# A change to a kernel

A Trainium2 kernel in raw Bass. Each change is traced through the code before it is run; then its result is given, and at the end why.

## The inputs

From the reference program:

~~~python
kernel_name = 'mk_gnn_resnorm_d4_gnn_r32_1e757e'
~~~

The reference program's inputs, by name, type and shape:

~~~text
x: float32 [50000, 256]
src: int32 [25000]
dst: int32 [25000]
edge_attr_256: float32 [25000, 256]
L0_gnn_Wq: float32 [256, 256]
L0_gnn_Wk: float32 [256, 256]
L0_gnn_Wv: float32 [256, 256]
L1_gnn_W1: float32 [256, 256]
L1_gnn_b1: float32 [256]
L1_gnn_W2: float32 [256, 256]
L1_gnn_b2: float32 [256]
L1_gnn_eps: float32 []
L1_gnn_gamma: float32 [256]
L1_gnn_beta: float32 [256]
L2_gnn_W: float32 [256, 256]
L2_gnn_att_src: float32 [8, 32]
L2_gnn_att_dst: float32 [8, 32]
L2_gnn_bias: float32 [256]
L2_gnn_ln_w: float32 [256]
L2_gnn_ln_b: float32 [256]
L3_gnn_Wq: float32 [256, 256]
L3_gnn_bq: float32 [256]
L3_gnn_Wk: float32 [256, 256]
L3_gnn_bk: float32 [256]
L3_gnn_Wv: float32 [256, 256]
L3_gnn_bv: float32 [256]
L3_gnn_We: float32 [256, 256]
L3_gnn_Ws: float32 [256, 256]
L3_gnn_bs: float32 [256]
~~~

## The kernel

This version passes the check below. Parts that the changes do not touch are left out, as marked.

~~~python
from contextlib import ExitStack
import concourse.bass as bass
from concourse import mybir
F32 = mybir.dt.float32
BF16 = mybir.dt.bfloat16
I32 = mybir.dt.int32
ALU = mybir.AluOpType
ACT = mybir.ActivationFunctionType
AX = mybir.AxisListType
P = 128
D = 256
H = 8
C = D // H
KC = D // P
# ... lines 15 to 31 left out
GU = 8
# ... lines 33 to 38 left out
GC = P // HI
# ... lines 40 to 57 left out
        def at(lag):
            return (None, unroll, s - lag) if 0 <= s - lag < total else None
# ... lines 60 to 71 left out
    top = ExitStack()
    with top:
        _build(nc, a, out, top)
def _build(nc, a, out, top):
    def dram(name, shape, dt=F32):
        return nc.dram_tensor(name, shape, dt).ap()
    def keep(name, shape, dt=F32):
        return top.enter_context(nc.sbuf_tensor(name, shape, dt))
# ... lines 80 to 92 left out
    ident = keep("ident", [P, P])
    iota = keep("iota", [P, P])
    eps_ln = keep("eps_ln", [P, 1])
    edge_rows = keep("edge_rows", [P, EC, 2], I32)
    first_row = keep("first_row", [1, HI * LO], I32)
    first_col = keep("first_col", [WB, 4], I32)
# ... lines 99 to 106 stand in the diff
    w3_kv = keep("w3_kv", [P, KC, 2 * D])
    w3_q = keep("w3_q", [P, KC, D])
# ... lines 109 to 115 stand in the diff
    BV = len(split_biases)
    LOADS = 11 + len(rows) + 2
    bias3 = keep("bias3", [P, BV * D], BF16)
# ... lines 119 to 124 stand in the diff
            def sb(name, shape, dt=F32):
                return ctx.enter_context(nc.sbuf_tensor(f"{tag}_{name}", shape, dt))
            def ps(name, banks=1):
                shape = [P, 512] if banks == 1 else [P, banks, 512]
                return ctx.enter_context(nc.psum_tensor(f"{tag}_{name}", shape, F32))
            def sem(name):
                used.append(nc.alloc_semaphore(f"{tag}_{name}"))
                return used[-1]
# ... lines 133 to 155 left out
    def row(ap, n, parts=P):
        return bass.AP(ap.tensor, ap.offset, [[0, parts], [1, n]])
# ... lines 158 to 329 left out
    def norm_buffers(sb, sem, tag):
        t = {"rows": sb(tag + "_rows", [P, 4, 2, D]), "parts": sb(tag + "_parts", [P, 4, 2, 6]),
             "moments": sb(tag + "_moments", [P, 4, 2, 2])}
        for name in ("dev", "rstd", "shift"):
            t[name] = sb(f"{tag}_{name}", [P, 4, 2])
        for name in ("filled", "measured", "merged", "rooted", "inverted", "shifted", "normed"):
            t[name] = sem(f"{tag}_{name}")
        return t
    def norm_measure(ve, t, u):
        ve.wait_ge(t["filled"], num(u) + 1)
        for h in range(2):
            last = nc.vector.bn_stats(t["parts"][:, ring(u, 4), h, :], t["rows"][:, ring(u, 4), h, :])
        last.then_inc(t["measured"], 1)
    def norm_merge(ve, t, u, spare):
        gate(ve, spare, t["measured"], num(u) + 1)
        for h in range(2):
            last = nc.vector.bn_aggr(t["moments"][:, ring(u, 4), h, :], t["parts"][:, ring(u, 4), h, :])
        last.then_inc(t["merged"], 1)
    def norm_root(act, t, u):
        act.wait_ge(t["merged"], num(u) + 1)
        nc.scalar.activation(t["dev"][:, ring(u, 4), :], t["moments"][:, ring(u, 4), :, 1], ACT.Sqrt,
                             bias=eps_ln[:, :]).then_inc(t["rooted"], 1)
    def norm_invert(ve, t, u):
        ve.wait_ge(t["rooted"], num(u) + 1)
        nc.vector.reciprocal(t["rstd"][:, ring(u, 4), :], t["dev"][:, ring(u, 4), :]).then_inc(t["inverted"], 1)
    def norm_shift(ve, t, u):
# ... lines 356 to 361 stand in the diff
            last = nc.scalar.activation(to[:, h, :], t["rows"][:, ring(u, 4), h, :], ACT.Identity,
                                        bias=t["shift"][:, ring(u, 4), h:h + 1], scale=t["rstd"][:, ring(u, 4), h:h + 1])
        last.then_inc(t["normed"], 1)
    def load_unit(sp, u, to, table, arrived, rows_of_last=P):
        if rows_of_last < P and is_last(u, UNITS):
            sp.dma_start(to[0:rows_of_last, 0, :], table[(TILES - 2) * P:N, :]).then_inc(arrived, 16)
# ... lines 368 to 381 left out
    def in_halves(bank):
        return bank[:, :].rearrange("p (h w) -> p h w", h=2)
    def both(row):
        return row[:, :].unsqueeze(1).to_broadcast([P, 2, D])
    def layer0(sb, ps, sem, sems, block):
# ... lines 387 to 401 left out
        qs = sb("qs", [P, 2, D])
# ... lines 403 to 405 left out
        xin = sb("xin", [P, 8, 2, D])
# ... lines 407 to 412 left out
        t_ps, q_ps = ps("t_ps"), ps("q_ps")
        kv_ps = [ps(f"kv_ps{k}") for k in range(2)]
        agg = [ps(f"agg{k}", 2) for k in range(2)]
# ... lines 416 to 422 left out
        hot_ready, summed, eps_added, inverse, divided, spare_ve = (sem("hot_ready"), sem("summed"), sem("eps_added"),
                                                                    sem("inverse"), sem("divided"), sem("spare_ve"))
# ... lines 425 to 590 left out
                        link(nc.vector.tensor_tensor(b3[:, 0:D], b3[:, 0:D], rows["L2_gnn_ln_b"][0:3, :], ALU.subtract))
# ... lines 592 to 702 left out
                                nc.vector.tensor_tensor(ln["rows"][:, u % 4, :, :], mean_msg[:, u % 2, :, :], xin[:, u % 8, :, :], ALU.add)\
# ... lines 704 to 710 left out
    def nodes1(sb, ps, sem, sems, block, att_own):
        xin = sb("xin", [P, 8, 2, D])
        cur = sb("cur", [P, 4, 2], I32)
        near_rows = sb("near_rows", [P, 4, 2, D])
# ... lines 715 to 725 left out
        inner = norm_buffers(sb, sem, "inner")
        outer = norm_buffers(sb, sem, "outer")
        agg_ps, zT_ps, hid_ps, xT_ps, h_ps = ps("agg"), ps("zT_ps"), ps("hid_ps"), ps("xT_ps"), ps("h_ps", 2)
# ... lines 729 to 731 left out
        zeroed, index, spare_gp, spare_ve, biased = sem("zeroed"), sem("index"), sem("spare_gp"), sem("spare_ve"), sem("biased")
# ... lines 733 to 738 left out
        with block() as blk:
# ... lines 740 to 777 left out
                        gp.tensor_tensor(xb[:, ring(u, 4), :, :], xin[:, ring(u, 8), :, :], both(rows["L1_gnn_b2"]), ALU.add)\
# ... lines 779 to 784 left out
                        gp.tensor_tensor(x2b[:, ring(u, 4), :, :], x2[:, ring(u, 4), :, :], both(rows["L2_gnn_ln_b"]), ALU.add)\
# ... lines 786 to 808 left out
                        nc.vector.tensor_tensor(inner["rows"][:, ring(u, 4), :, :], out_ps[ring(u, 2)][:, :].rearrange("p (h w) -> p h w", h=2),
                                                xb[:, ring(u, 4), :, :], ALU.add).then_inc(inner["filled"], 1)
# ... lines 811 to 823 left out
                            last = nc.vector.scalar_tensor_tensor(scaled[:, b, h, :], inner["rows"][:, ring(u, 4), h, :],
                                                                  inner["moments"][:, ring(u, 4), h, 0:1], rows["L1_gnn_gamma"][:, :],
                                                                  ALU.subtract, ALU.mult)
# ... lines 827 to 858 left out
                        nc.vector.scalar_tensor_tensor(outer["rows"][:, ring(u, 4), :, :], affine[:, ring(u, 2), :, :], 0.0, xin[:, ring(u, 8), :, :],
                                                       ALU.max, ALU.add).then_inc(outer["filled"], 1)
# ... lines 861 to 929 left out
            def _(act):
                def body(at):
# ... lines 932 to 945 left out
                    if u:
# ... lines 947 to 949 left out
                        for m in range(KC):
                            last = nc.scalar.activation(hid[:, ring(u, 2), m, :], hid_ps[:, m * 2 * P:(m + 1) * 2 * P], ACT.Relu,
                                                        bias=b1[:, m:m + 1])
# ... lines 953 to 985 left out
    def of_group(g):
        return 2 * min(GU, UNITS - GU * g)
    def head_columns(t, n):
        return t[:, 0:n * H].rearrange("p (h w) -> p w h", h=H)
    def spread(row, n):
        return row[0:n, :].unsqueeze(1).to_broadcast([n, 2, P])
    def top_run(g, n, run, of_edges):
        return nc.vector.tensor_tensor_scan(run, fresh[0:n, g, 0:P], of_edges, -BIG, ALU.add, ALU.max)
    def back_over(g, n, to, run):
        return nc.vector.tensor_tensor_scan(to[:, ::-1], fresh[0:n, g, 1:P + 1][:, ::-1], run[:, ::-1], -BIG, ALU.add, ALU.max)
# ... lines 996 to 1002 stand in the diff
        attr = sb("attr", [P, 4, D])
        att_edge = sb("att_edge", [P, 2, 2, P])
        near_score = sb("near_score", [P, P])
        e_row = sb("e_row", [P, 4, D])
        fifth = sb("fifth", [P, 2, P])
        top = sb("top", [P, P])
        total = sb("total", [P, P])
        share = sb("share", [P, 2, P])
        own_first = sb("own_first", [P, 2, P])
        xin = sb("xin", [P, XR, 2, D])
        hin = sb("hin", [P, HR, 2, D])
# ... lines 1014 to 1024 stand in the diff
        e_stored, stored = sems("e_stored", 4), sems("stored", 4)
        zeroed, hot_in, both_turned, both_copied = sem("zeroed"), sems("hot_in", HOT), sem("both_turned"), sem("both_copied")
        e_done, e_copied, near_all, score_summed, fifth_ready = (sem("e_done"), sem("e_copied"), sem("near_all"),
                                                                 sem("score_summed"), sem("fifth_ready"))
        less_ready, exped, share_ready, share_turned, chain = (sem("less_ready"), sem("exped"), sem("share_ready"), sem("share_turned"),
                                                               sem("chain"))
        first_copied, weighed, own_summed, own_done, based, scaled_done, spare_ve = (
            sem("first_copied"), sem("weighed"), sem("own_summed"), sem("own_done"), sem("based"),
            sem("scaled_done"), sem("spare_ve"))
        e_rows = by_chunk(e_d)
        edge_attr = a["edge_attr_256"]
        with block() as blk:
            @blk.gpsimd
            def _(gp):
                def body(s, at):
                    u = at(0)
                    if u is not None:
# ... lines 1042 to 1045 left out
                        for h in range(2):
                            gp.indirect_dma_start(out=near_rows[:, u % NR, h, :], out_offset=None, in_=hh_d,
                                                  in_offset=bass.IndirectOffsetOnAxis(ap=source_row[:, 2 * u + h:2 * u + h + 1], axis=0),
                                                  bounds_check=NPAD - 1, oob_is_err=False).then_inc(near_in[u % NR], 16)
                    u = at(17)
                    if u is not None:
                        gp.wait_ge(own_done, u + 1)
                        gp.wait_ge(x_in[u % XR], u // XR * 16 + 16)
                        gp.tensor_tensor(own[:, u % WR, :, :], own[:, u % WR, :, :], xin[:, u % XR, :, :], ALU.add).then_inc(based, 1)
                run_units(UNITS, 17, body)
            @blk.sync
            def _(sp):
                def body(s, at):
# ... lines 1059 to 1065 stand in the diff
                        if u >= HR:
                            sp.wait_ge(own_done, u - HR + 1)
                        sp.dma_start(hin[:, u % HR, :, :], hh_d[2 * u * P:(2 * u + 2) * P, 0:D].rearrange("(h p) w -> p h w", p=P))\
                          .then_inc(h_in[u % HR], 16)
                        if u >= 4:
                            sp.wait_ge(both_turned, u - 3 + LATER)
                        n = min(P, E - u * P)
                        sp.dma_start(attr[0:n, u % 4, :], edge_attr[u * P:u * P + n, :]).then_inc(attr_in[u % 4], 16)
# ... lines 1074 to 1080 stand in the diff
                    if u is not None:
                        sp.wait_ge(e_copied, u + 1 + LATER)
                        sp.dma_start(e_rows[:, u:u + 1, :].rearrange("p c w -> p (c w)"), e_row[:, u % 4, :]).then_inc(e_stored[u % 4], 16)
                run_units(UNITS, 5 + LATER, body)
# ... lines 1085 to 1087 left out
            def _(pe):
                def body(s, at):
# ... lines 1090 to 1102 left out
                    if u is not None or e is not None:
                        if k >= 1:
                            pe.wait_ge(e_copied, k)
                        if u is not None:
                            pe.wait_ge(hot_in[u % HOT], u // HOT * 16 + 16)
# ... lines 1108 to 1115 left out
                    if u is not None:
                        to = agg[u % 4]
# ... lines 1118 to 1130 stand in the diff
                        if e is not None:
                            for j in range(KC):
# ... lines 1133 to 1139 left out
                    if g is not None and g % GU == 0:
                        g //= GU
                        n = of_group(g) * H
                        pe.wait_ge(share_ready, g + 1)
# ... lines 1144 to 1161 left out
            def _(ve):
                mark, settle = marked(ve, chain)
                def body(s, at):
# ... lines 1165 to 1182 stand in the diff
                        ve.wait_ge(fifth_ready, g + 1)
                        mark(nc.vector.tensor_tensor(score_ps[0:n, 0:2 * P], fifth[0:n, :, :].rearrange("p k e -> p (k e)"),
# ... lines 1185 to 1191 left out
                    if u is not None:
                        w = 2 * u % (2 * GU)
# ... lines 1194 to 1200 stand in the diff
                    g = tops
                    if g is not None:
                        n = of_group(g) * H
                        settle()
# ... lines 1205 to 1214 stand in the diff
                        settle()
                        mark(back_over(g, n, top[0:n, :], score_ps[0:n, 2 * P:3 * P]))
                    g = shares
                    if g is not None:
                        n = of_group(g) * H
                        settle()
# ... lines 1221 to 1227 stand in the diff
                        settle()
                        mark(nc.vector.tensor_tensor(top[0:n, :], top[0:n, :], score_ps[0:n, P:2 * P], ALU.max))
                    g = shares
                    if g is not None:
                        n = of_group(g) * H
                        settle()
# ... lines 1234 to 1240 stand in the diff
                    if g is not None:
                        n = of_group(g) * H
# ... lines 1243 to 1246 left out
                    if g is not None:
                        n = of_group(g) * H
                        settle()
# ... lines 1250 to 1262 stand in the diff
                    if g is not None:
                        n = of_group(g) * H
                        settle()
                        if g:
                            ve.wait_ge(share_turned, g)
                        nc.vector.tensor_tensor(share[0:n, 0, :], score_ps[0:n, 0:P], total[0:n, :], ALU.mult)
# ... lines 1269 to 1283 stand in the diff
                        settle()
                        nc.vector.scalar_tensor_tensor(share[0:n, 1, :], score_ps[0:n, P:2 * P], -1.0, fresh[0:n, g, 0:P],
                                                       ALU.add, ALU.mult).then_inc(share_ready, 1)
                run_units(UNITS, 23, body)
            @blk.scalar
            def _(act):
                def body(s, at):
                    u = at(3)
                    if u is not None:
                        act.wait_ge(near_in[u % NR], u // NR * 32 + 32)
                        if u % GU == GU - 1 or u == UNITS - 1:
                            g, u0 = u // GU, u // GU * GU
# ... lines 1296 to 1303 stand in the diff
                        n = of_group(g) * H
# ... lines 1305 to 1310 left out
                    if u is not None or e is not None:
# ... lines 1312 to 1314 left out
                        of = slice(2 if u is None else 0, 2 if e is None else 4)
                        nc.scalar.activation(turned[:, k % 2, of, :].rearrange("p k e -> p (k e)"), work_ps[:, of.start * P:of.stop * P], ACT.Copy)\
# ... lines 1317 to 1335 stand in the diff
                        if u is not None:
                            if u % GU == 0 and u >= 2 * GU:
                                act.wait_ge(score_summed, u // GU - 1)
                            w, n = 2 * u % (2 * GU), of_group(u // GU)
                            last = nc.scalar.activation(att_edge[:, u // GU % 2, :, 0:n * H].rearrange("p k (h w) -> p w k h", h=H)[:, w:w + 2, :, :],
                                                        work_ps[:, D:D + 4 * H].rearrange("p (w k h) -> p w k h", w=2, k=2), ACT.Copy)
                        if e is not None:
                            if e >= 4:
# ... lines 1344 to 1352 stand in the diff
                        n = of_group(g) * H
# ... lines 1354 to 1356 left out
                    if g is not None and g % GU == 0:
                        g //= GU
                        n = of_group(g) * H
                        act.wait_ge(share_turned, g + 1)
                        if g >= 2:
                            act.wait_ge(own_summed, GU * (g - 1))
# ... lines 1363 to 1369 stand in the diff
                for k in range(4):
                    act.wait_ge(stored[k], 16 * (UNITS // 4))
    def edges3(sb, ps, sem, sems, block):
# ... lines 1373 to 1378 stand in the diff
        prod = sb("prod", [P, 2, D])
        x_ps = [ps(f"x_ps{k}") for k in range(2)]
        q_ps = [ps(f"q_ps{k}") for k in range(2)]
# ... lines 1382 to 1384 left out
        turned, copied, q_done, kv_done, q_biased = sem("turned"), sem("copied"), sem("q_done"), sem("kv_done"), sem("q_biased")
        joined, prodded, dotted = sem("joined"), sem("prodded"), sem("dotted")
        bias_in, kv_biased = sem("bias_in"), sem("kv_biased")
        out_rows = by_chunk(msg3_d)
        e_rows = by_chunk(e_d)
        with block() as blk:
# ... lines 1391 to 1399 left out
            @blk.sync
# ... lines 1401 to 1406 stand in the diff
                        sp.wait_ge(joined, num(c) - 7)
# ... lines 1408 to 1441 left out
            def _(act):
# ... lines 1443 to 1457 left out
                for k in range(8):
# ... lines 1459 to 1465 stand in the diff
                        ve.wait_ge(joined, num(c) + 1)
                        ve.wait_ge(q_biased, num(c) + 1)
# ... lines 1468 to 1472 left out
                    if c:
                        b = ring(c, 2)
# ... lines 1475 to 1481 stand in the diff
                        ve.wait_ge(kv_done, num(c) + 1)
                        nc.vector.tensor_tensor(of_chunk[:, :], of_chunk[:, :], kv_bias[:, :], ALU.add).then_inc(kv_biased, 1)
                    c = at(3)
                    if c:
                        ve.wait_ge(prodded, num(c) + 1)
                        nc.vector.tensor_reduce(kv[:, ring(c, 8), 2 * D:2 * D + H], prod[:, ring(c, 2), :].rearrange("p (h c) -> p h c", h=H),
                                                axis=AX.X, op=ALU.add).then_inc(dotted, 1)
# ... lines 1489 to 1499 left out
    def nodes3(sb, ps, sem, sems, block):
        MR, XR, WR = 24, 8, 6
        xin = sb("xin", [P, XR, 2, D])
# ... lines 1503 to 1505 left out
        top = sb("top", [P, P])
# ... lines 1507 to 1509 left out
        share = sb("share", [P, P])
# ... lines 1511 to 1516 stand in the diff
              "spread": sb("ln_spread", [P, 4, 2]), "back": sb("ln_back", [P, 4, 2]), "rstd": sb("ln_rstd", [P, 4, 2]), "shift": sb("ln_shift", [P, 4, 2])}
        for name in ("measured", "merged", "shifted", "normed"):
            ln[name] = sem("ln_" + name)
        agg = [ps(f"agg{k}") for k in range(4)]
        xT_ps = [ps(f"xT_ps{k}") for k in range(2)]
        score_ps, share_ps = ps("score_ps"), ps("share_ps")
        x_in, msg_in, stored = sems("x_in", XR), [sems(f"msg_in{k}", 2) for k in range(MR)], sems("stored", 4)
        based, small = sem("based"), sem("small")
        hot_ready, weighed, x_turned, x_copied, summed, spare_ve = (sem("hot_ready"), sem("weighed"), sem("x_turned"), sem("x_copied"),
                                                                    sem("summed"), sem("spare_ve"))
        scored, score_turned, less_ready, exped, share_ready, share_turned, chain = (
            sem("scored"), sem("score_turned"), sem("less_ready"), sem("exped"), sem("share_ready"), sem("share_turned"), sem("chain"))
        def group_at(at):
            return lambda lag: at(lag) // GU if at(lag) is not None and at(lag) % GU == 0 else None
        with block() as blk:
# ... lines 1532 to 1537 stand in the diff
                        r = u % MR
                        if u >= MR:
                            sp.wait_ge(weighed, u - MR + 1)
                        load_windows(sp, (None, 8, u), first, [(msg3_d, msg[:, r, :, :], msg_in[r])])
                    u = at(12)
                    if u is not None:
                        if u >= XR:
                            sp.wait_ge(x_turned, u - XR + 1)
# ... lines 1546 to 1548 left out
            def _(gp):
                link = chained(gp, small)
                link(gp.memset(minus_half[:, :], -0.5))
                def body(s, at):
# ... lines 1553 to 1560 left out
                    if u is not None:
                        b = u % 4
                        gp.wait_ge(ln["merged"], u + 1)
                        if u >= 4:
                            gp.wait_ge(ln["normed"], u - 3)
                        link(gp.tensor_scalar(ln["spread"][:, b, :], ln["moments"][:, b, :, 1], LN_EPS, None, ALU.add))
                        link(gp.tensor_tensor(ln["rstd"][:, b, :], ln["spread"][:, b, :], minus_half[:, :], ALU.pow))
                        link(gp.tensor_tensor(ln["back"][:, b, :], ln["moments"][:, b, :, 0], ln["rstd"][:, b, :], ALU.mult))
                        gp.tensor_scalar(ln["shift"][:, b, :], ln["back"][:, b, :], -1.0, None, ALU.mult).then_inc(ln["shifted"], 1)
                run_units(UNITS, 20, body)
            @blk.vector
            def _(ve):
                mark, settle = marked(ve, chain)
                def body(s, at):
# ... lines 1575 to 1582 stand in the diff
                        ve.wait_ge(share_turned, u // GU + 1)
                        if u >= WR:
                            ve.wait_ge(summed, u - WR + 1)
                        nc.vector.tensor_tensor(by_head(weighted[:, u % WR, :, :]), by_head(msg[:, u % MR, :, 0:D]),
                                                over_head(of_tiles[:, 2 * u % (2 * GU):2 * u % (2 * GU) + 2, :]), ALU.mult).then_inc(weighed, 1)
# ... lines 1588 to 1637 left out
            def _(pe):
                def body(s, at):
                    group = group_at(at)
                    g = group(10)
                    if g is not None:
                        n = of_group(g) * H
                        pe.wait_ge(scored, g + 1)
# ... lines 1645 to 1657 stand in the diff
                        if u >= 2:
                            pe.wait_ge(x_copied, u - 1)
# ... lines 1660 to 1665 left out
                    if u is not None:
                        pe.wait_ge(x_copied, u + 1)
                        pe.wait_ge(hot_ready, u + 1)
                        if u >= 4:
                            pe.wait_ge(ln["normed"], u - 3)
                        pe.wait_ge(weighed, u + 1)
                        for h in range(2):
                            to = agg[u % 4][:, h * D:(h + 1) * D]
                            for k in range(KC):
# ... lines 1675 to 1680 stand in the diff
                def body(s, at):
                    group = group_at(at)
# ... lines 1683 to 1690 left out
                    if u is not None:
# ... lines 1692 to 1694 left out
                        for h in range(2):
                            last = nc.scalar.activation(y[:, u % 4, h, :], agg[u % 4][:, h * D:(h + 1) * D], ACT.Identity,
                                                        bias=ln["shift"][:, u % 4, h:h + 1], scale=ln["rstd"][:, u % 4, h:h + 1])
# ... lines 1698 to 1703 left out
                    if g is not None:
                        u0, n = GU * g, of_group(g)
# ... lines 1706 to 1727 left out
    def layers_1_and_2():
        with ExitStack() as ctx:
            att_own = ctx.enter_context(nc.sbuf_tensor("att_own", [P, TILES, 2 * H], F32))
            stage(lambda *tools: nodes1(*tools, att_own), "nodes1")
# ... lines 1732 to 1737 stand in the diff
_INS = ["x", "src", "dst", "edge_attr_256", "L0_gnn_Wq", "L0_gnn_Wk", "L0_gnn_Wv", "L1_gnn_W1", "L1_gnn_b1", "L1_gnn_W2",
        "L1_gnn_b2", "L1_gnn_eps", "L1_gnn_gamma", "L1_gnn_beta", "L2_gnn_W", "L2_gnn_att_src", "L2_gnn_att_dst",
        "L2_gnn_bias", "L2_gnn_ln_w", "L2_gnn_ln_b", "L3_gnn_Wq", "L3_gnn_bq", "L3_gnn_Wk", "L3_gnn_bk", "L3_gnn_Wv",
        "L3_gnn_bv", "L3_gnn_We", "L3_gnn_Ws", "L3_gnn_bs"]
# ... lines 1742 to 1756 left out
~~~

## The check

Each version is built for the chip and then run in the instruction-level simulator with its race detector on. The run must end, and the outputs must be finite and agree with the reference within bounds. A version can fail by a data race, a semaphore race, a deadlock, NaN or inf, wrong values, a read of memory that it has not written, or a refusal by the build. The simulator fills memory that was never written with NaN and refuses most reads of bytes that still belong to an earlier tile. The race detector takes semaphore waits and drains, with what follows from them, as order. Queue order serves between TensorE's matmuls and transposes, except in the row-tile case below; on another engine it does not order a compute instruction's write after an earlier compute instruction's read, whatever the distance. It also counts as data races, when nothing orders them, two engines on one PSUM bank and 32-partition quadrant, reads included; two matmuls from different row tiles of one tiling mode into one bank and quadrant; and two Pool instructions in which different Q7 cores both read or both write the same 16 partitions, the cores being counted from each operand's start partition. A wait on an engine's compute instruction covers its earlier compute instructions. Most reads of SBUF or PSUM bytes last written under another tensor's name are refused, padding included.

## Change 1, to the kernel above

~~~diff
--- before.py
+++ after.py
@@ -99,8 +99,6 @@
     tile_base = keep("tile_base", [P, TILES])
     target_rel = keep("target_rel", [P, TILES])
     source_row = keep("source_row", [P, TILES], I32)
-    w0_kv = keep("w0_kv", [P, KC, 2 * D])
-    w0_q = keep("w0_q", [P, KC, D])
     w1_a = keep("w1_a", [P, KC, D])
     w1_b = keep("w1_b", [P, KC, D])
     w2_h = keep("w2_h", [P, KC, D + 2 * H])
@@ -109,7 +107,7 @@
     w3_e = keep("w3_e", [P, KC, D])
     w3_s = keep("w3_s", [P, KC, D])
     rows = {n: keep("row_" + n, [P, D]) for n in
-            ("L1_gnn_b2", "L1_gnn_gamma", "L1_gnn_beta", "L2_gnn_ln_w", "L2_gnn_ln_b", "L3_gnn_bq", "L3_gnn_bs")}
+            ("L1_gnn_b2", "L1_gnn_gamma", "L1_gnn_beta", "L2_gnn_ln_w", "L2_gnn_ln_b")}
     b1 = keep("b1", [P, KC])
     gin = keep("gin", [P, 1])
     split_biases = ("L2_gnn_bias",)
@@ -119,6 +117,9 @@
     go_on = keep("go_on", [P, GROUPS_OF_UNITS, P + 2], BF16)
     fresh = keep("fresh", [P, GROUPS_OF_UNITS, P + 2], BF16)
     ones3 = keep("ones3", [P, P], BF16)
+    for_layer0 = ExitStack()
+    w0_kv = for_layer0.enter_context(nc.sbuf_tensor("w0_kv", [P, KC, 2 * D], F32))
+    w0_q = for_layer0.enter_context(nc.sbuf_tensor("w0_q", [P, KC, D], F32))
     def stage(body, tag):
         used = []
         with ExitStack() as ctx:
@@ -356,6 +357,9 @@
         ve.wait_ge(t["inverted"], num(u) + 1)
         nc.vector.scalar_tensor_tensor(t["shift"][:, ring(u, 4), :], t["moments"][:, ring(u, 4), :, 0], -1.0,
                                        t["rstd"][:, ring(u, 4), :], ALU.mult, ALU.mult).then_inc(t["shifted"], 1)
+    def two_norms(s, inner, outer):
+        of = slice(0 if inner is not None else 1, 2 if outer is not None else 1)
+        return s % 4, of
     def norm_apply(act, t, u, to):
         act.wait_ge(t["shifted"], num(u) + 1)
         for h in range(2):
@@ -996,7 +1000,7 @@
     def sum_run(g, n, run, of_edges):
         return nc.vector.tensor_tensor_scan(run, go_on[0:n, g, 0:P], of_edges, 0.0, ALU.mult, ALU.add)
     def nodes2(sb, ps, sem, sems, block, att_own):
-        NR, HR, XR, WR, HOT, LATER = 16, 5, 9, 4, 19, 12
+        NR, HR, XR, WR, HOT, LATER = 20, 5, 8, 4, 20, 12
         near_rows = sb("near_rows", [P, NR, 2, D + H])
         hot = sb("hot", [P, HOT, 2, P])
         turned = sb("turned", [P, 2, 4, P])
@@ -1014,11 +1018,14 @@
         weighted = sb("weighted", [P, WR, 2, D])
         own = sb("own", [P, WR, 2, D])
         x3 = sb("x3", [P, 4, 2, D])
-        inner = {"parts": sb("inner_parts", [P, 4, 2, 6]), "moments": sb("inner_moments", [P, 4, 2, 2]),
-                 "dev": sb("inner_dev", [P, 4, 2]), "rstd": sb("inner_rstd", [P, 4, 2]), "shift": sb("inner_shift", [P, 4, 2])}
-        for name in ("filled", "measured", "merged", "rooted", "inverted", "shifted", "normed"):
-            inner[name] = sem("inner_" + name)
-        outer = norm_buffers(sb, sem, "outer")
+        inner_parts, outer_parts = sb("inner_parts", [P, 4, 2, 6]), sb("outer_parts", [P, 4, 2, 6])
+        outer_rows = sb("outer_rows", [P, 4, 2, D])
+        moments = sb("moments", [P, 4, 2, 2, 2])
+        dev, rstd, shift = (sb(name, [P, 4, 2, 2]) for name in ("dev", "rstd", "shift"))
+        filled, outer_filled, inner_measured, outer_measured = sem("filled"), sem("outer_filled"), sem("inner_measured"), sem("outer_measured")
+        inner_merged, outer_merged, rooted, inverted, shifted = (sem("inner_merged"), sem("outer_merged"), sem("rooted"), sem("inverted"),
+                                                                 sem("shifted"))
+        inner_normed, outer_normed = sem("inner_normed"), sem("outer_normed")
         agg = [ps(f"agg{k}") for k in range(4)]
         work_ps, score_ps, share_ps, own_ps = ps("work_ps"), ps("score_ps"), ps("share_ps"), ps("own_ps")
         near_in, attr_in, x_in, h_in = sems("near_in", NR), sems("attr_in", 4), sems("x_in", XR), sems("h_in", HR)
@@ -1059,7 +1066,7 @@
                     u = at(0)
                     if u is not None:
                         if u >= HOT:
-                            sp.wait_ge(inner["filled"], u - HOT + 1)
+                            sp.wait_ge(filled, u - HOT + 1)
                         sp.dma_start(hot[:, u % HOT, :, :].rearrange("p h w -> p (h w)"), hot_d[u, :, :]).then_inc(hot_in[u % HOT], 16)
                     u = at(13)
                     if u is not None:
@@ -1074,7 +1081,7 @@
                     u = at(15)
                     if u is not None:
                         if u >= XR:
-                            sp.wait_ge(outer["filled"], u - XR + 1)
+                            sp.wait_ge(outer_filled, u - XR + 1)
                         sp.dma_start(xin[:, u % XR, :, :], x2_d[2 * u * P:(2 * u + 2) * P, :].rearrange("(h p) w -> p h w", p=P))\
                           .then_inc(x_in[u % XR], 16)
                     u = at(5 + LATER)
@@ -1118,13 +1125,13 @@
                         pe.wait_ge(weighed, u + 1)
                         pe.wait_ge(based, u + 1)
                         if u >= 4:
-                            pe.wait_ge(outer["filled"], u - 3)
+                            pe.wait_ge(outer_filled, u - 3)
                         for h in range(2):
                             cols = to[:, h * D:(h + 1) * D]
                             nc.tensor.matmul(cols, hot[:, u % HOT, h, :], weighted[:, u % WR, h, :], start=True, stop=False)
                             nc.tensor.matmul(cols, ones3[:, :], bias3[:, 0:D], start=False, stop=False)
                             last = nc.tensor.matmul(cols, ident[:, :], own[:, u % WR, h, :], start=False, stop=True)
-                        last.then_inc(inner["filled"], 1)
+                        last.then_inc(filled, 1)
                     u, e, k = at(2), at(2 + LATER), s - 2
                     if u is not None or e is not None:
                         pe.wait_ge(both_copied, k + 1)
@@ -1165,18 +1172,15 @@
                     if s < NR:
                         nc.vector.memset(near_rows[:, s, :, :], 0.0).then_inc(zeroed, 1)
                     tops, shares = (g // GU if g is not None and g % GU == 0 else None for g in (at(12), at(14)))
-                    u = at(20)
-                    if u is not None:
-                        norm_invert(ve, inner, (None, 8, u))
-                    u = at(23)
-                    if u is not None:
-                        norm_invert(ve, outer, (None, 8, u))
-                    u = at(20)
-                    if u is not None:
-                        norm_shift(ve, inner, (None, 8, u))
-                    u = at(23)
-                    if u is not None:
-                        norm_shift(ve, outer, (None, 8, u))
+                    if at(20) is not None or at(23) is not None:
+                        b, of = two_norms(s - 1, at(20), at(23))
+                        ve.wait_ge(rooted, s - 19)
+                        nc.vector.reciprocal(rstd[:, b, of, :], dev[:, b, of, :]).then_inc(inverted, 1)
+                    if at(20) is not None or at(23) is not None:
+                        b, of = two_norms(s - 1, at(20), at(23))
+                        ve.wait_ge(inverted, s - 19)
+                        nc.vector.scalar_tensor_tensor(shift[:, b, of, :], moments[:, b, of, :, 0], -1.0, rstd[:, b, of, :], ALU.mult, ALU.mult)\
+                            .then_inc(shifted, 1)
                     g = tops
                     if g is not None:
                         n = of_group(g) * H
@@ -1194,7 +1198,7 @@
                         ve.wait_ge(own_summed, u + 1)
                         ve.wait_ge(h_in[u % HR], u // HR * 16 + 16)
                         if u >= WR:
-                            ve.wait_ge(inner["filled"], u - WR + 1)
+                            ve.wait_ge(filled, u - WR + 1)
                         less_one = own_ps[:, w * H:(w + 2) * H].rearrange("p (h w) -> p h w", h=2)
                         nc.vector.scalar_tensor_tensor(by_head(own[:, u % WR, :, :]), over_head(less_one), 1.0, by_head(hin[:, u % HR, :, :]),
                                                        ALU.add, ALU.mult).then_inc(own_done, 1)
@@ -1205,10 +1209,10 @@
                         mark(top_run(g, n, score_ps[0:n, 2 * P:3 * P], score_ps[0:n, 0:P]))
                     u = at(19)
                     if u is not None:
-                        ve.wait_ge(inner["filled"], u + 1)
-                        for h in range(2):
-                            last = nc.vector.bn_stats(inner["parts"][:, u % 4, h, :], agg[u % 4][:, h * D:(h + 1) * D])
-                        last.then_inc(inner["measured"], 1)
+                        ve.wait_ge(filled, u + 1)
+                        for h in range(2):
+                            last = nc.vector.bn_stats(inner_parts[:, u % 4, h, :], agg[u % 4][:, h * D:(h + 1) * D])
+                        last.then_inc(inner_measured, 1)
                     g = tops
                     if g is not None:
                         n = of_group(g) * H
@@ -1221,7 +1225,10 @@
                         mark(back_over(g, n, total[0:n, :], score_ps[0:n, 2 * P:3 * P]))
                     u = at(22)
                     if u is not None:
-                        norm_measure(ve, outer, (None, 8, u))
+                        ve.wait_ge(outer_filled, u + 1)
+                        for h in range(2):
+                            last = nc.vector.bn_stats(outer_parts[:, u % 4, h, :], outer_rows[:, u % 4, h, :])
+                        last.then_inc(outer_measured, 1)
                     g = tops
                     if g is not None:
                         n = of_group(g) * H
@@ -1234,7 +1241,7 @@
                         mark(nc.vector.tensor_tensor(total[0:n, :], total[0:n, :], score_ps[0:n, P:2 * P], ALU.add))
                     u = at(21)
                     if u is not None:
-                        ve.wait_ge(inner["normed"], u + 1)
+                        ve.wait_ge(inner_normed, u + 1)
                         nc.vector.tensor_tensor(in_halves(agg[u % 4]), in_halves(agg[u % 4]), both(rows["L2_gnn_ln_w"]), ALU.mult)\
                             .then_inc(scaled_done, 1)
                     g = tops
@@ -1250,13 +1257,16 @@
                         mark(nc.vector.reciprocal(total[0:n, :], total[0:n, :]))
                     u = at(19)
                     if u is not None:
-                        norm_merge(ve, inner, (None, 8, u), spare_ve)
+                        ve.wait_ge(inner_measured, u + 1)
+                        for h in range(2):
+                            last = nc.vector.bn_aggr(moments[:, s % 4, 0, h, :], inner_parts[:, u % 4, h, :])
+                        last.then_inc(inner_merged, 1)
                     u = at(16)
                     if u is not None:
                         of_tiles = head_columns(share_ps, of_group(u // GU))
                         ve.wait_ge(share_turned, u // GU + 1)
                         if u >= WR:
-                            ve.wait_ge(inner["filled"], u - WR + 1)
+                            ve.wait_ge(filled, u - WR + 1)
                         nc.vector.tensor_tensor(by_head(weighted[:, u % WR, :, :]), by_head(near_rows[:, u % NR, :, 0:D]),
                                                 over_head(of_tiles[:, 2 * u % (2 * GU):2 * u % (2 * GU) + 2, :]), ALU.mult).then_inc(weighed, 1)
                     g = shares
@@ -1269,15 +1279,18 @@
                         mark(nc.vector.tensor_tensor(score_ps[0:n, P:2 * P], score_ps[0:n, P:2 * P], total[0:n, :], ALU.mult))
                     u = at(22)
                     if u is not None:
-                        norm_merge(ve, outer, (None, 8, u), spare_ve)
+                        ve.wait_ge(outer_measured, u + 1)
+                        for h in range(2):
+                            last = nc.vector.bn_aggr(moments[:, s % 4, 1, h, :], outer_parts[:, u % 4, h, :])
+                        last.then_inc(outer_merged, 1)
                     u = at(21)
                     if u is not None:
                         ve.wait_ge(scaled_done, u + 1)
                         ve.wait_ge(x_in[u % XR], u // XR * 16 + 16)
                         if u >= 4:
-                            ve.wait_ge(outer["normed"], u - 3)
-                        nc.vector.tensor_tensor(outer["rows"][:, u % 4, :, :], in_halves(agg[u % 4]), xin[:, u % XR, :, :], ALU.add)\
-                            .then_inc(outer["filled"], 1)
+                            ve.wait_ge(outer_normed, u - 3)
+                        nc.vector.tensor_tensor(outer_rows[:, u % 4, :, :], in_halves(agg[u % 4]), xin[:, u % XR, :, :], ALU.add)\
+                            .then_inc(outer_filled, 1)
                     g = shares
                     if g is not None:
                         n = of_group(g) * H
@@ -1296,8 +1309,12 @@
                             n = of_group(g)
                             if g:
                                 act.wait_ge(score_summed, g)
-                            nc.scalar.activation(head_columns(near_score, n).rearrange("p (u w) h -> p u w h", w=2),
-                                                 near_rows[:, u0 % NR:u0 % NR + n // 2, :, D:D + H], ACT.Copy).then_inc(near_all, 1)
+                            to = head_columns(near_score, n).rearrange("p (u w) h -> p u w h", w=2)
+                            ahead = min(n // 2, NR - u0 % NR)
+                            last = nc.scalar.activation(to[:, 0:ahead, :, :], near_rows[:, u0 % NR:u0 % NR + ahead, :, D:D + H], ACT.Copy)
+                            if ahead < n // 2:
+                                last = nc.scalar.activation(to[:, ahead:n // 2, :, :], near_rows[:, 0:n // 2 - ahead, :, D:D + H], ACT.Copy)
+                            last.then_inc(near_all, 1)
                     g = at(11)
                     if g is not None and g % GU == 0:
                         g //= GU
@@ -1317,19 +1334,22 @@
                             .then_inc(both_copied, 1)
                     u = at(20)
                     if u is not None:
-                        act.wait_ge(inner["shifted"], u + 1)
+                        b = (s - 1) % 4
+                        act.wait_ge(shifted, s - 19)
                         for h in range(2):
                             last = nc.scalar.activation(agg[u % 4][:, h * D:(h + 1) * D], agg[u % 4][:, h * D:(h + 1) * D], ACT.Identity,
-                                                        bias=inner["shift"][:, u % 4, h:h + 1], scale=inner["rstd"][:, u % 4, h:h + 1])
-                        last.then_inc(inner["normed"], 1)
+                                                        bias=shift[:, b, 0, h:h + 1], scale=rstd[:, b, 0, h:h + 1])
+                        last.then_inc(inner_normed, 1)
                     u = at(23)
                     if u is not None:
                         if u >= 4:
                             act.wait_ge(stored[u % 4], u // 4 * 16)
-                        norm_apply(act, outer, (None, 8, u), x3[:, u % 4, :, :])
-                    u = at(19)
-                    if u is not None:
-                        norm_root(act, inner, (None, 8, u))
+                        b = (s - 1) % 4
+                        act.wait_ge(shifted, s - 19)
+                        for h in range(2):
+                            last = nc.scalar.activation(x3[:, u % 4, h, :], outer_rows[:, u % 4, h, :], ACT.Identity,
+                                                        bias=shift[:, b, 1, h:h + 1], scale=rstd[:, b, 1, h:h + 1])
+                        last.then_inc(outer_normed, 1)
                     u, e, k = at(2), at(2 + LATER), s - 2
                     if u is not None or e is not None:
                         act.wait_ge(e_done, k + 1)
@@ -1344,9 +1364,13 @@
                                 act.wait_ge(e_stored[e % 4], e // 4 * 16)
                             last = nc.scalar.activation(e_row[:, e % 4, :], work_ps[:, 0:D], ACT.Copy)
                         last.then_inc(e_copied, 1)
-                    u = at(22)
-                    if u is not None:
-                        norm_root(act, outer, (None, 8, u))
+                    if at(19) is not None or at(22) is not None:
+                        b, of = two_norms(s, at(19), at(22))
+                        if at(19) is not None:
+                            act.wait_ge(inner_merged, at(19) + 1)
+                        if at(22) is not None:
+                            act.wait_ge(outer_merged, at(22) + 1)
+                        nc.scalar.activation(dev[:, b, of, :], moments[:, b, of, :, 1], ACT.Sqrt, bias=eps_ln[:, :]).then_inc(rooted, 1)
                     g = at(12)
                     if g is not None and g % GU == 0:
                         g //= GU
@@ -1363,7 +1387,7 @@
                         nc.scalar.activation(own_first[:, g % 2, 0:n], own_ps[:, P:P + n], ACT.Copy, scale=-1.0 / BIG).then_inc(first_copied, 1)
                     u = at(24)
                     if u is not None:
-                        act.wait_ge(outer["normed"], u + 1)
+                        act.wait_ge(outer_normed, u + 1)
                         act.dma_start(x3_d[2 * u * P:(2 * u + 2) * P, :].rearrange("(h p) w -> p h w", p=P), x3[:, u % 4, :, :])\
                            .then_inc(stored[u % 4], 16)
                 run_units(UNITS, 24, body)
@@ -1373,6 +1397,7 @@
         xg = sb("xg", [P, 8, 2, D])
         e_row = sb("e_row", [P, 8, D])
         kv_bias = sb("kv_bias", [P, 2 * D])
+        q_bias = sb("q_bias", [P, D])
         xT = sb("xT", [P, 2, 2, KC, P])
         qs = sb("qs", [P, 2, D])
         kv = sb("kv", [P, 8, 2 * D + H])
@@ -1401,6 +1426,7 @@
             def _(sp):
                 for k, name in enumerate(("L3_gnn_bk", "L3_gnn_bv")):
                     sp.dma_start(kv_bias[:, k * D:(k + 1) * D], row(a[name], D)).then_inc(bias_in, 16)
+                sp.dma_start(q_bias[:, :], row(a["L3_gnn_bq"], D)).then_inc(bias_in, 16)
                 def body(at):
                     c = at(0)
                     if had(c, 8):
@@ -1459,7 +1485,7 @@
                     act.wait_ge(stored[k], 16 * ((EC - k + 7) // 8))
             @blk.vector
             def _(ve):
-                ve.wait_ge(bias_in, 2 * 16)
+                ve.wait_ge(bias_in, 3 * 16)
                 def body(at):
                     c = at(3)
                     if c:
@@ -1475,7 +1501,7 @@
                         ve.wait_ge(q_done, num(c) + 1)
                         if had(c, 2):
                             ve.wait_ge(prodded, num(c) - 1)
-                        nc.vector.tensor_tensor(qs[:, b, :], q_ps[b][:, 0:D], rows["L3_gnn_bq"][:, :], ALU.add).then_inc(q_biased, 1)
+                        nc.vector.tensor_tensor(qs[:, b, :], q_ps[b][:, 0:D], q_bias[:, :], ALU.add).then_inc(q_biased, 1)
                     c = at(2)
                     if c:
                         of_chunk = kv_ps[ring(c, 4)]
@@ -1511,6 +1537,8 @@
         hot = sb("hot", [P, 4, 2, P])
         weighted = sb("weighted", [P, WR, 2, D])
         xT = sb("xT", [P, 2, KC, 2, P])
+        root_bias = sb("root_bias", [P, D])
+        bias_in = sem("bias_in")
         minus_half = sb("minus_half", [P, 2])
         y = sb("y", [P, 4, 2, D])
         ln = {"parts": sb("ln_parts", [P, 4, 2, 6]), "moments": sb("ln_moments", [P, 4, 2, 2]),
@@ -1532,6 +1560,7 @@
             @blk.sync
             def _(sp):
                 first = [None] * 8
+                sp.dma_start(root_bias[:, :], row(a["L3_gnn_bs"], D)).then_inc(bias_in, 16)
                 def body(s, at):
                     u = at(0)
                     if u is not None:
@@ -1575,8 +1604,10 @@
                     group = group_at(at)
                     u = at(20)
                     if u is not None:
+                        if u == 0:
+                            ve.wait_ge(bias_in, 16)
                         ve.wait_ge(summed, u + 1)
-                        nc.vector.tensor_tensor(in_halves(agg[u % 4]), in_halves(agg[u % 4]), both(rows["L3_gnn_bs"]), ALU.add).then_inc(based, 1)
+                        nc.vector.tensor_tensor(in_halves(agg[u % 4]), in_halves(agg[u % 4]), both(root_bias), ALU.add).then_inc(based, 1)
                     u = at(17)
                     if u is not None:
                         of_tiles = head_columns(share_ps, of_group(u // GU))
@@ -1645,13 +1676,6 @@
                         if g:
                             pe.wait_ge(less_ready, g)
                         nc.tensor.transpose(score_ps[0:n, 0:P], score[:, 0:n], ident[:, :]).then_inc(score_turned, 1)
-                    g = group(16)
-                    if g is not None:
-                        n = of_group(g) * H
-                        pe.wait_ge(share_ready, g + 1)
-                        if g:
-                            pe.wait_ge(weighed, GU * g)
-                        nc.tensor.transpose(share_ps[:, 0:n], share[0:n, :], ident[0:n, 0:n]).then_inc(share_turned, 1)
                     u = at(18)
                     if u is not None:
                         pe.wait_ge(x_in[u % XR], u // XR * 16 + 16)
@@ -1675,6 +1699,13 @@
                                 nc.tensor.matmul(to, xT[:, u % 2, k, h, :], w3_s[:, k, :], start=k == 0, stop=False)
                             last = nc.tensor.matmul(to, hot[:, u % 4, h, :], weighted[:, u % WR, h, :], start=False, stop=True)
                         last.then_inc(summed, 1)
+                    g = group(16)
+                    if g is not None:
+                        n = of_group(g) * H
+                        pe.wait_ge(share_ready, g + 1)
+                        if g:
+                            pe.wait_ge(weighed, GU * g)
+                        nc.tensor.transpose(share_ps[:, 0:n], share[0:n, :], ident[0:n, 0:n]).then_inc(share_turned, 1)
                 run_units(UNITS, 19, body)
             @blk.scalar
             def _(act):
@@ -1732,6 +1763,7 @@
             stage(lambda *tools: nodes2(*tools, att_own), "nodes2")
     stage(prepare, "prepare")
     stage(layer0, "layer0")
+    for_layer0.close()
     layers_1_and_2()
     stage(edges3, "edges3")
     stage(nodes3, "nodes3")
~~~

### Trace

1. The hunks in diff order.
 - `w0_kv` and `w0_q` move to an `ExitStack` `for_layer0`, closed after layer0.
 - `rows` loses `L3_gnn_bq` and `L3_gnn_bs`.
 - `two_norms` is added.
 - nodes2 sets NR 16→20, XR 9→8, HOT 19→20. The inner and outer norms share `moments`, `dev`, `rstd`, `shift` (ring of 4 by step), with one reciprocal, shift and sqrt per step. `gate` on `spare_ve` becomes a plain wait, and the `near_score` copy is split at the ring end.
 - edges3 gets `q_bias`; nodes3 gets `root_bias` and `bias_in`.
 - In nodes3 the PE share transpose moves behind the at(19) matmuls.

2. Lifetime of `w0_*`. They are entered after `ones3`, the last printed `keep`, and closed after `stage(layer0, ...)` and before `att_own` is allocated. Stage buffers opened above them are gone by then, so freeing is last-in first-out. Could a later stage read them? The printed later stages use `w1`, `w2`, `w3` weights only. The hidden preparation lines still see both names, since they are bound before `stage` is called.

3. `LOADS = 11 + len(rows) + 2` falls by two. Does the load count follow? The term uses `len(rows)` and so moves with the dictionary; the loading loop is left out. The printed readers of the two removed rows are one in edges3 and one in nodes3, and both are replaced.

4. Space in nodes2, per partition. Freed: 4096 + 2048 for `w0`, 2 × 1024 for rows, together 8192. Added: four `near_rows` slots of 2·264·4 = 2112, which is 8448; one hot slot, 1024; minus one xin slot, 2048. Net growth is 7424 − 8192 = −768. The norm buffers are equal: `moments` 128 bytes against 64 + 64, `outer_rows` the same size as before. edges3 and nodes3 each gain 1024 bytes and lose 8192. It fits.

5. `near_rows` with 20 slots. `if s < NR` memsets slots 0..19 at steps 0..19, each before the first gather of that slot at step s; the Pool wait is in left-out lines. Can Vector reach step 19 without Pool's gather of unit 19? Vector's step 18 works on units near 2 or earlier at the lags of 16, whose inputs were gathered long before, so no cycle appears.
 The split copy: u0=0 gives slots 0..7; u0=8 gives 8..15; u0=16 gives ahead=min(8,4)=4, slots 16..19, then `near_rows[:, 0:4]` for units 20..23, which are slots 0..3. u0=24 gives 4..11, u0=32 gives 12..19. For a short last group, n//2 is its unit count. One increment follows the last part, and a wait on an engine's compute instruction covers its earlier compute instructions.

6. XR=8: the load of u at step u+15 waits `outer_filled` ≥ u−7, which is unit u−8, produced at step u+13. Pool's read of the same slot comes before `based`, then `filled`, then `outer_filled`, so it is covered. HOT=20: unit u waits `filled` for u−20, produced at step u−2. Both close.

7. Counting the fused norm. Scalar at step s roots inner unit s−19 and outer unit s−22, once per step from s=19. After step s, `rooted` is s−18. Vector at step s waits s−19, the value after step s−1: at s=20, 1; at s=23, 4, where the outer half first appears. There `two_norms(22, at(19)=3, at(22)=0)` gave slot 2 and slice(0,2), and Vector at 23 computes slot (23−1)%4=2 with slice(0,2).
 At the tail, with U units, step U+21 has outer only: slice(1,2); Vector at U+22 has at(20)=None, at(23)=U−1, the same slice. `inverted` and `shifted` follow the same s−19, and Scalar's apply at s uses `(s - 1) % 4`. No step in 19..U+21 lacks both units, so the counts have no gap.

8. Ring reuse. `moments` slot b is written at step s and read by sqrt at s and by the shift at s+1; it is rewritten at s+4. Is the write behind the same-engine shift read? Vector at s+4 has waited `inverted` from its reciprocal of s+4, which follows the shift of s+1, so it is covered; its wait on `rooted` from step s+3 covers the sqrt. `dev` rewritten by Scalar at s+4 follows its wait on `shifted`, past the reciprocal of s+1. At the very tail Scalar still waits `shifted` for at(23). `rstd` and `shift` rewritten at s+5 follow `rooted` from Scalar's step s+4, later in Scalar's order than its applies at s+1. The parts rings have the same Vector waits.

9. Dropping `gate`: `ve.wait_ge(inner_measured, u + 1)` stands before `bn_aggr`, the read-after-write the Trainium skill's Vector page says the pipeline drain does not make safe. The needed wait is present. Each of the new semaphores has a single incrementing engine.

10. Does the later inner sqrt deadlock? Scalar at step s first applies, needing `shifted` from Vector's start of s, which needs `rooted` from Scalar's s−1. It then copies after `e_done`, then waits `inner_merged` and `outer_merged` of step s. Vector's merges at s need `filled` (PE, lag 18) and `outer_filled` (Vector, s−1, on `inner_normed` from Scalar's s−1). PE in step s needs `both_copied`, issued before the sqrt, and `e_copied` from s−1. No wait points forward.

11. In-place `agg` apply: Scalar's wait on `shifted` follows Vector's `bn_stats` on that bank at the previous step, so the bank handover is ordered. PE's reuse still waits `outer_filled`.

12. Bias loads. edges3 posts three DMAs of 16 and Vector waits 48, the full total, so none can be partial. nodes3 posts one and waits 16 before the first use; `both(root_bias)` slices it as it did a row.

13. PE transpose move in nodes3, g at step 8g+16. It waits `share_ready` g+1 and `weighed` 8g; unit 8g−1 is weighed at step 8g+16. Now at(19) for unit 8g−3 runs first, needing `weighed` 8g−2, from step 8g+14, and older `normed`. None needs `share_turned` g+1, first needed by Vector at step 8g+17. For Vector's weighing of 8g−1, `summed` wants unit 8g−7, at step 8g+12. No cycle, and the waits moved with the transpose.

14. Weighing: no fault followed. The riskiest new access is Vector's rewrite of shared `moments` and `rstd` slots; `ve.wait_ge(rooted, s - 19)` and `ve.wait_ge(inverted, s - 19)` close it. The forecast is a pass, with the hidden load and Pool wait lines as remaining doubt.

Verdict before the run: it passes the check (chance of passing: 86 in 100).

### Result

The version passed the check.

## Why change 1 passed

A near version was refused by the build:

~~~text
AssertionError: ran out of SBUF while allocating tensor nodes2_outer_rows (dt.float32[128, 4, 2, 256]); need 8192B, have 3936B (base=225408, top=229344)
  line 135, in stage: body(sb, ps, sem, sems, nc.Block)
  line 1751, in <lambda>: stage(lambda *tools: nodes2(*tools, att_own), "nodes2")
  line 1021, in nodes2: outer_rows = sb("outer_rows", [P, 4, 2, D])
  line 126, in sb: return ctx.enter_context(nc.sbuf_tensor(f"{tag}_{name}", shape, dt))
~~~

From that version to this one (the hunks that bear on the fault; 7 others are left out):

~~~diff
--- before.py
+++ after.py
@@ -100,6 +100,4 @@
     target_rel = keep("target_rel", [P, TILES])
     source_row = keep("source_row", [P, TILES], I32)
-    w0_kv = keep("w0_kv", [P, KC, 2 * D])
-    w0_q = keep("w0_q", [P, KC, D])
     w1_a = keep("w1_a", [P, KC, D])
     w1_b = keep("w1_b", [P, KC, D])
@@ -110,5 +108,5 @@
     w3_s = keep("w3_s", [P, KC, D])
     rows = {n: keep("row_" + n, [P, D]) for n in
-            ("L1_gnn_b2", "L1_gnn_gamma", "L1_gnn_beta", "L2_gnn_ln_w", "L2_gnn_ln_b", "L3_gnn_bq", "L3_gnn_bs")}
+            ("L1_gnn_b2", "L1_gnn_gamma", "L1_gnn_beta", "L2_gnn_ln_w", "L2_gnn_ln_b")}
     b1 = keep("b1", [P, KC])
     gin = keep("gin", [P, 1])
@@ -120,4 +118,7 @@
     fresh = keep("fresh", [P, GROUPS_OF_UNITS, P + 2], BF16)
     ones3 = keep("ones3", [P, P], BF16)
+    for_layer0 = ExitStack()
+    w0_kv = for_layer0.enter_context(nc.sbuf_tensor("w0_kv", [P, KC, 2 * D], F32))
+    w0_q = for_layer0.enter_context(nc.sbuf_tensor("w0_q", [P, KC, D], F32))
     def stage(body, tag):
         used = []
@@ -1000,5 +1001,5 @@
         return nc.vector.tensor_tensor_scan(run, go_on[0:n, g, 0:P], of_edges, 0.0, ALU.mult, ALU.add)
     def nodes2(sb, ps, sem, sems, block, att_own):
-        NR, HR, XR, WR, HOT, LATER = 18, 5, 9, 4, 20, 12
+        NR, HR, XR, WR, HOT, LATER = 20, 5, 8, 4, 20, 12
         near_rows = sb("near_rows", [P, NR, 2, D + H])
         hot = sb("hot", [P, HOT, 2, P])
@@ -1309,6 +1310,10 @@
                             if g:
                                 act.wait_ge(score_summed, g)
-                            nc.scalar.activation(head_columns(near_score, n).rearrange("p (u w) h -> p u w h", w=2),
-                                                 near_rows[:, u0 % NR:u0 % NR + n // 2, :, D:D + H], ACT.Copy).then_inc(near_all, 1)
+                            to = head_columns(near_score, n).rearrange("p (u w) h -> p u w h", w=2)
+                            ahead = min(n // 2, NR - u0 % NR)
+                            last = nc.scalar.activation(to[:, 0:ahead, :, :], near_rows[:, u0 % NR:u0 % NR + ahead, :, D:D + H], ACT.Copy)
+                            if ahead < n // 2:
+                                last = nc.scalar.activation(to[:, ahead:n // 2, :, :], near_rows[:, 0:n // 2 - ahead, :, D:D + H], ACT.Copy)
+                            last.then_inc(near_all, 1)
                     g = at(11)
                     if g is not None and g % GU == 0:
@@ -1752,4 +1764,5 @@
     stage(prepare, "prepare")
     stage(layer0, "layer0")
+    for_layer0.close()
     layers_1_and_2()
     stage(edges3, "edges3")
~~~

The tightest place is SBUF in nodes2. The message decides the rule: the stage's tensors and everything still allocated must fit below top=229344. The Trainium skill's SBUF page gives 224 KiB per partition and about 208 KiB usable after descriptor scratch. The message's top is just under 224 KiB and does not say where the scratch lies.

The near version kept `w0_kv` (4096 bytes), `w0_q` (2048) and two bias rows (2048) to the end, with NR=18 and XR=9. At `outer_rows` it had 3936 bytes and needed 8192, 4256 short.

The passing version gets back 8192 through `for_layer0.close()` and the shorter `rows`, and 2048 through XR=8. Two more `near_rows` slots cost 4224. The net is 6016, so 9952 bytes stand before `outer_rows` and 1760 after it. `moments`, `dev`, `rstd` and `shift` take 320, leaving 1440 before any padding.

The close comes after `stage(layer0, ...)` and before `att_own`, and the printed later stages read neither weight.

A second risk is the ring end: at NR=20, u0=16 would slice 16:24. `ahead = min(n // 2, NR - u0 % NR)` splits the read. The near version's unsplit slice at NR=18 was not run, since the build stopped first.

On a chip. No chip run of this version is shown, and a pass in the simulator leaves that open.

The trace in hindsight. The forecast was right. Step 4 decided the space question: its net of −768 agrees with the message. The kernel before the change had two fewer `near_rows` slots and one fewer hot slot than the near version, 5248 bytes, so about 672 were free against 1440 now. Step 4 compared only with the passing kernel and formed no margin, which was 1440 bytes before padding. Step 5 closed the ring end with the right slots. Step 10 is one step off: `outer_filled` of unit s−22 rests on `inner_normed` from Scalar's step s−2. The wait on Scalar's s−1 is Vector's own at(21) wait in step s, which stands before the merges, so no wait points forward all the same. Steps 3, 5, 10 and 13 rest partly on left-out lines: the load loop, Pool's `zeroed` wait, and PE lags. The pass settles these doubts for the simulator only.

To carry over. When a change deepens SBUF rings in a nearly full stage, add up in bytes what it adds against what it frees, and check that each freed tensor is closed after its last reader and before that stage allocates. Check too that a grouped slice of the ring still ends inside the new depth.
